# A change to a kernel

A Trainium2 kernel in raw Bass. Each change is traced through the code before it is run; then its result is given, and at the end why.

## The inputs

From the reference program:

~~~python
kernel_name = 'mk_conv_preact_d2_conv_nchw64_r2_cadf5b'
~~~

The reference program's inputs, by name, type and shape:

~~~text
x: float32 [8, 32, 128, 128]
L0_conv_depthwise_weights: float32 [32, 1, 3, 3]
L0_conv_pointwise_weights: float32 [32, 32, 1, 1]
L0_conv_attention_weights: float32 [32, 32]
L0_conv_global_attention_weight: float32 [32, 32]
L1_conv_w_off: float32 [64, 32, 3, 3]
L1_conv_w_conv: float32 [32, 32, 3, 3]
L1_conv_b_conv: float32 [32]
~~~

## The kernel

This version passes the check below. Parts that the changes do not touch are left out, as marked.

~~~python
import concourse.bass as bass
from concourse import mybir
from contextlib import ExitStack
def deformable_preact_kernel(nc, x, dw_w, pw_w, att_w, glob_w, off_w, conv_w, conv_b, out):
    fp32 = mybir.dt.float32
    int32 = mybir.dt.int32
    ALU = mybir.AluOpType
    ACT = mybir.ActivationFunctionType
    AX = mybir.AxisListType.X
    NB, C, H, W = x.shape
    Q = C
    P = 4 * Q
    S = H // 2
    BL = H // 4
    WP = W + 2
    HQ, WQ = H // 2, W // 2
    WQP = WQ + 2
    KR = 8
    NK = HQ // KR
    NG = BL // 4
    CH = KR * WQ
    TAPS = 9
    EPS = 1e-5
# ... lines 24 to 32 stand in the diff
            return ctx.enter_context(nc.sbuf_tensor(name, shape, dt))
        def pb(name, shape):
# ... lines 35 to 42 stand in the diff
        row_wts = [sb(f"row_wts{n}", [P, 2, KR, WQ]) for n in range(2)]
        col_wts = [sb(f"col_wts{n}", [P, KR, 2, WQ]) for n in range(2)]
        dv = [sb(f"dv{n}", [P, KR + 1, WQ]) for n in range(2)]
# ... lines 46 to 49 left out
        side2 = sb("side2", [P, KR, 2, WQ])
        mapped = sb("mapped", [P, 4 * KR, WQ])
        w1_base = sb("w1_base", [P, 3, 2 * C])
        w1 = sb("w1", [P, 3, 2 * C])
        wo_base = sb("wo_base", [P, 3, P])
        wo = [sb(f"wo{n}", [P, 3, P]) for n in range(2)]
        w2_base = sb("w2_base", [P, 3, 2 * C])
        w2 = sb("w2", [P, 3, 2 * C])
        mean_x = sb("mean_x", [P, 1])
# ... lines 59 to 66 stand in the diff
        minus_one = sb("minus_one", [P, 1])
        newton = sb("newton", [Q, 1])
        bias_1 = sb("bias_1", [P, 1])
        bias_o = sb("bias_o", [P, 2])
        bias_2 = sb("bias_2", [P, 1])
        conv_b_col = sb("conv_b_col", [P, 1])
        far = [sb(f"far{n}", [P, NK]) for n in range(2)]
        far_image = sb("far_image", [P, NB])
# ... lines 75 to 101 left out
        mix_t = flat[:, 4030:4062]
        off_ps = [pb(f"off_ps{n}", [P, 2 * CH]) for n in range(2)]
        c1_ps = [pb(f"c1_ps{n}", [P, 4 * W]) for n in range(2)]
# ... lines 105 to 115 stand in the diff
        b1_summed = sem("b1_summed")
        bo_summed = sem("bo_summed")
        b2_summed = sem("b2_summed")
        b1_ready = sem("b1_ready")
        bo_ready = sem("bo_ready")
        b2_ready = sem("b2_ready")
        conv1_done = sem("conv1_done")
        x1_ready = sem("x1_ready")
        off_done = sem("off_done")
        off_used = sem("off_used")
        wts_ready = sem("wts_ready")
        maps_ready = sem("maps_ready")
        centre_ready = sem("centre_ready")
        mapped_ready = sem("mapped_ready")
        side_done = sem("side_done")
        conv2_done = sem("conv2_done")
        out_ready = sem("out_ready")
# ... lines 133 to 151 left out
        def _(sp):
            sp.dma_start(w_off_sb, off_w.rearrange("o c a b -> o (c a b)")).then_inc(s_load, DMA)
            sp.dma_start(w_conv_sb, conv_w.rearrange("o c a b -> o (c a b)")).then_inc(s_load, DMA)
            sp.dma_start(pw_sb, pw_w.rearrange("o c a b -> o (c a b)")).then_inc(s_load, DMA)
            sp.dma_start(soft_in[:, 0, :], att_w).then_inc(s_load, DMA)
            sp.dma_start(soft_in[:, 1, :], glob_w).then_inc(s_load, DMA)
            for j in range(4):
# ... lines 159 to 184 stand in the diff
                        lo = max(lo, 0) if hh == 0 else lo
                        hi = min(hi, HQ - 1) if hh == 1 else hi
                        c0, c1 = (0, WQ + 1) if wh == 0 else (WQ - 1, W)
                        d0 = 1 if wh == 0 else 0
                        q = 2 * wh + hh
                        for odd in range(2):
                            a = lo + (odd - lo) % 2
# ... lines 192 to 198 stand in the diff
                for wh in range(2):
                    for hh in range(2):
                        q = 2 * wh + hh
                        s = (HQ * hh + 2 * KR * dc) // 2
                        for odd in range(2):
                            sp.dma_start(map_pairs[Q + Q * odd:2 * Q + Q * odd, s:s + KR, 1 + WQ * wh:1 + WQ * wh + WQ],
                                         mapped[Q * q:Q * q + Q, base + odd:base + 2 * KR - 1 + odd:2, :])\
                              .then_inc(map_moved[dc], DMA)
                wait_apart(map_moved[dc], MAP_DMAS * DMA * i + 8 * DMA)
                for hh in range(2):
                    s = (HQ * hh + 2 * KR * dc) // 2
                    a = max(s, 1)
                    e = min(s + KR, S - 1)
                    sp.dma_start(map_pairs[3 * Q:P, a - 1:s + KR - 1, 1:W + 1],
# ... lines 213 to 280 stand in the diff
                    for k in range(NK):
                        for band in range(NS):
                            wait_apart(source_used, NK * NS * b + NS * k + band + 1)
                            for q in range(4):
                                for r in range(4):
                                    sp.dma_start(source[Q * q:Q * q + Q, r:BL:4, :],
                                                 x1_rows[0][Q * r:Q * r + Q, 8 * band:8 * band + 8, :])\
                                      .then_inc(source_loaded, DMA)
                        if k % 2 == 1:
# ... lines 290 to 299 stand in the diff
            pe.wait_ge(s_setup["dve"], 2)
            for t in range(TAPS):
# ... lines 302 to 306 left out
            nc.tensor.matmul(c1_ps[0][0:32, 0:32], soft_e[:, 1, :], ident[0:32, 0:32], start=True, stop=True)\
              .then_inc(s_setup["pe"], 1)
            pe.wait_ge(s_setup["dve"], 3)
# ... lines 310 to 322 stand in the diff
                for t in range(2):
                    for kx in range(3):
# ... lines 325 to 331 stand in the diff
                if m == 1:
# ... lines 333 to 339 stand in the diff
                for kx in range(3):
                    last = nc.tensor.matmul(c1_ps[0][:, 0:1], wo[par][:, kx, :], mean_1[par][:, :],
                                            start=(kx == 0), stop=(kx == 2))
                last.then_inc(bo_summed, 1)
            def conv2(i, n):
                if n == 0:
                    pe.wait_ge(b2_ready, i + 1)
                    pe.wait_ge(map_moved[0], MAP_DMAS * DMA * (i + 1))
                if n <= 2:
                    pe.wait_ge(map_moved[n + 1], MAP_DMAS * DMA * (i + 1))
                for m in range(*OUT_STEPS[n]):
                    if m >= 2:
                        pe.wait_ge(out_ready, 8 * i + m - 1)
                    conv_2rows(c2_ps[m % 2], w2, map_pairs, OUT_GROUPS[m]).then_inc(conv2_done, 1)
            def offsets(par, k):
                for n in range(2):
# ... lines 356 to 362 stand in the diff
                    if k == 0:
# ... lines 364 to 391 stand in the diff
                turn(2 * n + 1, 1, True, True)
                turn(2 * n + 2, 0, True, True)
            turn(NB - 1, 1, True, False)
# ... lines 395 to 399 left out
            pe.wait_ge(is_far_ready, 1)
            with pe.If(pe.value_load(is_far[0:1, 0:1], min_val=0, max_val=1) != 0):
# ... lines 402 to 408 stand in the diff
                        pe.wait_ge(halo_x1[half], 4 * DMA * (v + 1))
                    for k in range(NK):
                        pe.wait_ge(off_used, NK * v + k - 1)
                        offsets(0, k)
                    pe.wait_ge(w2_ready, v + 1)
                    pe.wait_ge(out_ready, 8 * v)
                    mean_sum(c2_ps[0], 0, w2, mean_1[0]).then_inc(b2_summed, 1)
# ... lines 416 to 418 left out
        def _(act):
            act.wait_ge(s_setup["dve"], 1)
            for a in range(2):
                nc.scalar.activation(soft_e[:, a, :], soft_in[:, a, :], ACT.Exp, bias=soft_m[:, a:a + 1],
                                     accum_out=soft_s[:, a:a + 1]).then_inc(s_setup["act"], 1)
            def x1_group(i, par, m, prev):
                g = m
                if m == 0:
                    act.wait_ge(b1_summed, i + 1)
# ... lines 428 to 434 stand in the diff
                                     c1_ps[m % 2][:, :].rearrange("p (b w) -> p b w", b=4),
                                     ACT.Identity, bias=bias_1[:, :]).then_inc(x1_ready, 1)
            def offset_biases(i):
                act.wait_ge(bo_summed, i + 1)
                src = c1_ps[0][:, 0:1]
# ... lines 440 to 445 stand in the diff
                    act.wait_ge(side_done, NK * i + k - 1)
                    act.wait_ge(centre_ready, NK * i + k - 1)
                dr = off_ps[k % 2][:, 0:2 * CH:2].rearrange("p (h w) -> p h w", h=KR)
                dc = off_ps[k % 2][:, 1:2 * CH:2].rearrange("p (h w) -> p h w", h=KR)
                n = k % 2
                act.activation(row_wts[n][:, 0, :, :], dr, ACT.Relu, bias=bias_o[:, 0:1])
# ... lines 452 to 457 stand in the diff
                act.activation(off_ps[n][:, :], off_ps[n][:, :], ACT.Relu, bias=minus_one[:, :],
                               accum_out=far[par][:, k:k + 1]).then_inc(off_used, 1)
            def clamp(i, part):
                act.wait_ge(quad_x1[part], 8 * DMA * (i + 1))
                lo, hi = (0, HQ // 2) if part == 0 else (HQ // 2, HQ + 2)
                dst, src = (0, 1) if part == 0 else (HQ + 1, HQ)
                for q in ((0, 2) if part == 0 else (1, 3)):
                    d0 = 1 - q // 2
                    act.activation(x1_quads[Q * q:Q * q + Q, dst, d0:d0 + WQ + 1],
                                   x1_quads[Q * q:Q * q + Q, src, d0:d0 + WQ + 1], ACT.Copy).then_inc(clamped, 1)
                act.wait_ge(clamped, 8 * i + 4 * part + 2)
                act.activation(x1_quads[0:64, lo:hi, 0:1], x1_quads[0:64, lo:hi, 1:2], ACT.Copy).then_inc(clamped, 1)
                act.activation(x1_quads[64:128, lo:hi, WQ + 1:WQ + 2], x1_quads[64:128, lo:hi, WQ:WQ + 1],
                               ACT.Copy).then_inc(clamped, 1)
# ... lines 472 to 487 stand in the diff
                turn(2 * n + 2, 0, True, True)
            turn(NB - 1, 1, True, False)
            act.wait_ge(is_far_ready, 1)
# ... lines 491 to 498 stand in the diff
                    for k in range(NK):
                        act.wait_ge(off_done, NK * v + k + 1)
                        act.wait_ge(mapped_ready, NK * v + k)
                        for a in range(2):
# ... lines 503 to 508 stand in the diff
            pool.memset(centre_tap[:, :], 0.0).then_inc(pool_step, 1)
            pool.memset(minus_one[:, :], -1.0)
            pool.memset(ones[:, :], 1.0)
            pool.wait_ge(pool_step, 2)
            pool.affine_select(out=ident, in_=ident, compare_op=ALU.not_equal, fill=1.0, base=0,
                               pattern=[[-1, 64]], channel_multiplier=1).then_inc(s_setup["pool"], 1)
            pool.affine_select(out=centre_tap[:, :], in_=centre_tap[:, :], compare_op=ALU.not_equal, fill=1.0,
                               base=-Q, pattern=[[-1, 2 * C]], channel_multiplier=1).then_inc(s_setup["pool"], 1)
            pool_base = 2
            def turn(i, prev):
                steps = [0]
                def step(ins):
                    steps[0] += 1
                    ins.then_inc(pool_step, 1)
                def settle(apart=False):
                    pool.wait_ge(pool_step, pool_base + POOL_STEPS * i + steps[0])
                    if apart:
                        pool.sem_inc(pool_step, 1)
                        steps[0] += 1
# ... lines 528 to 572 left out
        def _(dve):
            steps = [0]
            base = [0]
            def step(ins):
                steps[0] += 1
                return ins.then_inc(dve_step, 1)
            def settle(apart=False):
                dve.wait_ge(dve_step, base[0] + steps[0])
                if apart:
                    dve.sem_inc(dve_step, 1)
                    steps[0] += 1
# ... lines 584 to 590 left out
            dve.tensor_scalar(soft_m, soft_r, -1.0, None, ALU.mult).then_inc(s_setup["dve"], 1)
            dve.wait_ge(s_setup["act"], 2)
# ... lines 593 to 597 left out
            for r in range(4):
                step(dve.tensor_copy(att_rep[:, Q * r:Q * r + Q], soft_e[:, 0, :]))
# ... lines 600 to 606 stand in the diff
            dve.tensor_copy(pg, c1_ps[1][0:32, 0:32]).then_inc(s_setup["dve"], 1)
            dve.wait_ge(s_setup["pe"], 3)
            step(dve.tensor_copy(mix_t, c2_ps[0][:, 0:32]))
            settle()
            for rp in range(2):
                for ky in range(3):
# ... lines 613 to 619 left out
                        off_ps[0][p, 192 * ky:192 * ky + 192].rearrange("p (x c o) -> p x o c", x=3, o=2)))
                    step(dve.tensor_copy(w2_base[p, :, C * rp:C * rp + C],
# ... lines 622 to 632 stand in the diff
                    step(dve.tensor_copy(mean[Q * q:Q * q + Q, :], mv[:, 0:1]))
                settle()
                step(dve.tensor_scalar(rs[:, :].bitcast(int32), var_eps[:, :].bitcast(int32), -0.5,
                                       float(0x5f3759df), ALU.mult, ALU.add))
                for _ in range(4):
                    settle()
                    step(dve.tensor_scalar(newton[:, :], rs[:, :], rs[:, :], var_eps[:, :], ALU.mult, ALU.mult))
                    settle()
                    step(dve.tensor_scalar(newton[:, :], newton[:, :], -0.5, 1.5, ALU.mult, ALU.add))
                    settle()
                    step(dve.tensor_tensor(rs[:, :], rs[:, :], newton[:, :], ALU.mult))
                settle()
# ... lines 645 to 680 stand in the diff
            def prepare_conv2(i, par):
                pads(map_pairs, mean_1[par])
# ... lines 683 to 700 stand in the diff
                dve.wait_ge(wts_ready, NK * i + k + 1)
                def both_sides(rows):
                    a = rows
                    return bass.AP(tensor=a.tensor, offset=a.offset,
                                   ap=[list(a.ap[0]), list(a.ap[1]), [1, 2], [1, WQ]])
                def twice(w):
                    return bass.AP(tensor=w.tensor, offset=w.offset,
                                   ap=[list(w.ap[0]), list(w.ap[1]), [0, 2], [1, WQ]])
                step(dve.tensor_tensor(side[:, :, :, :], both_sides(dhv[n][:, 1:KR + 1, 0:WQ]),
# ... lines 710 to 723 stand in the diff
                if k >= 4:
                    dve.wait_ge(map_moved[k // 2 - 2], MAP_DMAS * DMA * (i + 1))
# ... lines 726 to 766 stand in the diff
                steps[0] = 0
                turn(i, par, prev, nxt)
# ... lines 769 to 776 left out
            dve.wait_ge(off_used, NK * NB)
            dve.reduce_max(far_image[:, NB - 1:NB], far[1][:, :], AX).then_inc(far_ready, 1)
# ... lines 779 to 790 left out
            def general_chunk(b, k):
# ... lines 792 to 805 left out
                for band in range(NS):
                    dve.wait_ge(source_loaded, 16 * DMA * (NK * NS * b + NS * k + band + 1))
                    step(dve.memset(dist[:, 0:1, 0:1], 0.0))
                    with dve.Fori(0, 32) as row:
# ... lines 810 to 823 left out
                        dve.tensor_tensor(total, total, term, ALU.add).then_inc(hat_step, 1)
                    dve.wait_ge(hat_step, (((b * NK + k) * NS + band) * 32 + 32) * (4 * W + 6) + 1)
                    dve.sem_inc(source_used, 1)
                dve.sem_inc(mapped_ready, 1)
            dve.wait_ge(is_far_ready, 1)
            with dve.If(dve.value_load(is_far[0:1, 0:1], min_val=0, max_val=1) != 0):
                dve.wait_ge(grid_ready, 9)
                dve.sem_inc(source_used, 1)
                dve.sem_inc(hat_step, 1)
                general_base = start + DVE_STEPS * NB
                with dve.Fori(0, NB) as b:
# ... lines 835 to 849 stand in the diff
_INS = ['x', 'L0_conv_depthwise_weights', 'L0_conv_pointwise_weights', 'L0_conv_attention_weights',
        'L0_conv_global_attention_weight', 'L1_conv_w_off', 'L1_conv_w_conv', 'L1_conv_b_conv']
# ... lines 852 to 869 left out
~~~

## The check

Each version is built for the chip and then run in the instruction-level simulator with its race detector on. The run must end, and the outputs must be finite and agree with the reference within bounds. A version can fail by a data race, a semaphore race, a deadlock, NaN or inf, wrong values, a read of memory that it has not written, or a refusal by the build. The simulator fills memory that was never written with NaN and refuses most reads of bytes that still belong to an earlier tile.

## Change 1, to the kernel above

~~~diff
--- before.py
+++ after.py
@@ -24,9 +24,12 @@
     DMA = 16
     MAP_DMAS = 12
     STORES = 4
-    OUT_GROUPS = [0, 1, 5, 2, 6, 3, 7, 4]
+    X_DMAS = [5, 4]
+    OUT_GROUPS = [0, 1, 5, 2, 3, 4, 6, 7]
     OUT_STEPS = [(0, 1), (1, 3), (3, 5), (5, 8)]
-    STORE_BLOCKS = [(0, 8), (8, 32)]
+    STORE_BLOCKS = [(0, 8), (8, 16), (16, 32)]
+    STORE_AFTER = [2, 5, 8]
+    CONV1_PLAN = [(0, 0), (0, 0), (0, 0), (0, 1), (1, 4), (4, 6), (6, 8), (8, 8)]
     ctx = ExitStack()
     with ctx:
         def sb(name, shape, dt=fp32):
@@ -35,8 +38,7 @@
             return ctx.enter_context(nc.psum_tensor(name, shape, fp32))
         def sem(name):
             return ctx.enter_context(nc.semaphore(name))
-        x_pairs = sb("x_pairs", [P, S + 1, WP])
-        x1_pairs = sb("x1_pairs", [P, S, WP])
+        pairs = [sb(f"pairs{n}", [P, S, WP]) for n in range(2)]
         map_pairs = sb("map_pairs", [P, S, WP])
         x1_rows = [sb(f"x1_rows{n}", [P, BL, W]) for n in range(2)]
         x1_quads = sb("x1_quads", [P, HQ + 2, WQP])
@@ -59,8 +61,9 @@
         mean_1 = [sb(f"mean_1{n}", [P, 1]) for n in range(2)]
         rstd_1 = [sb(f"rstd_1{n}", [P, 1]) for n in range(2)]
         rstd_x = sb("rstd_x", [P, 1])
-        stats = sb("stats", [P, 10, 6])
-        stats_c = side2[0:Q, 0:4, 0, 0:60].rearrange("p q (n s) -> p q n s", s=6)
+        stats_x = sb("stats_x", [P, NG, 6])
+        stats_1 = sb("stats_1", [P, NG, 6])
+        stats_c = side2[0:Q, 0:4, 0, 0:6 * NG].rearrange("p q (n s) -> p q n s", s=6)
         mv = sb("mv", [Q, 2])
         var_eps = sb("var_eps", [Q, 1])
         rs = sb("rs", [Q, 1])
@@ -105,11 +108,11 @@
         c2_ps = [pb(f"c2_ps{n}", [P, 4 * W]) for n in range(2)]
         s_load = sem("weights_loaded")
         s_setup = {e: sem(f"setup_{e}") for e in ("pool", "dve", "act", "pe")}
-        x_loaded = sem("x_loaded")
+        x_loaded = [sem(f"x_loaded{n}") for n in range(2)]
         halo_x1 = [sem(f"x1_pairs_loaded{n}") for n in range(2)]
         quad_x1 = [sem(f"x1_quads_loaded{n}") for n in range(2)]
         map_moved = [sem(f"map_moved{n}") for n in range(4)]
-        stored = [sem(f"stored{n}") for n in range(2)]
+        stored = [sem(f"stored{n}") for n in range(3)]
         w1_ready = sem("w1_ready")
         wo_ready = sem("wo_ready")
         w2_ready = sem("w2_ready")
@@ -159,26 +162,32 @@
                 sp.dma_start(dw_sb[Q * j:Q * j + Q, :], dw_w.rearrange("c o a b -> c (o a b)")).then_inc(s_load, DMA)
                 sp.dma_start(conv_b_col[Q * j:Q * j + Q, :],
                              conv_b.rearrange("(c o) -> c o", o=1)).then_inc(s_load, DMA)
-            def load_x(i):
+            def load_x(i, par, half):
+                base = half * S // 2
                 for j in range(4):
-                    lo, hi = (1 if j == 0 else 0), (S - 1 if j == 3 else S)
+                    lo, hi = base, base + S // 2
+                    if j == 0:
+                        lo = max(lo, 1)
+                    if j == 3:
+                        hi = min(hi, S - 1)
                     first = 2 * lo - 1 + j
                     rows = x[i, :, first:first + 2 * (hi - lo) - 1:2, :]
-                    sp.dma_start(x_pairs[Q * j:Q * j + Q, lo:hi, 1:W + 1], rows).then_inc(x_loaded, DMA)
-                sp.dma_start(x_pairs[0:Q, S:S + 1, 1:W + 1], x[i, :, H - 1:H, :]).then_inc(x_loaded, DMA)
+                    sp.dma_start(pairs[par][Q * j:Q * j + Q, lo:hi, 1:W + 1], rows).then_inc(x_loaded[half], DMA)
+                if half == 0:
+                    sp.dma_start(pairs[par][0:Q, 0:1, 1:W + 1], x[i, :, H - 1:H, :]).then_inc(x_loaded[half], DMA)
             def move_x1_pairs(par, half):
                 lo, hi = half * BL // 2, (half + 1) * BL // 2
                 for odd in range(2):
                     src, dst = (slice(0, 3 * Q), slice(Q, P)) if odd == 0 else (slice(Q, P), slice(0, 3 * Q))
-                    sp.dma_start(x1_pairs[dst, 2 * lo + odd:2 * hi - 1 + odd:2, 1:W + 1],
+                    sp.dma_start(pairs[par][dst, 2 * lo + odd:2 * hi - 1 + odd:2, 1:W + 1],
                                  x1_rows[par][src, lo:hi, :]).then_inc(halo_x1[half], DMA)
                 a = max(lo, 1)
-                sp.dma_start(x1_pairs[0:Q, 2 * a:2 * hi - 1:2, 1:W + 1],
+                sp.dma_start(pairs[par][0:Q, 2 * a:2 * hi - 1:2, 1:W + 1],
                              x1_rows[par][3 * Q:P, a - 1:hi - 1, :]).then_inc(halo_x1[half], DMA)
                 e = min(hi, BL - 1)
-                sp.dma_start(x1_pairs[3 * Q:P, 2 * lo + 1:2 * e:2, 1:W + 1],
+                sp.dma_start(pairs[par][3 * Q:P, 2 * lo + 1:2 * e:2, 1:W + 1],
                              x1_rows[par][0:Q, lo + 1:e + 1, :]).then_inc(halo_x1[half], DMA)
-            def move_x1_quads(half):
+            def move_x1_quads(par, half):
                 for wh in range(2):
                     for hh in range(2):
                         lo, hi = ((-1, HQ // 2 - 2) if half == 0 else (HQ // 2 - 1, HQ))
@@ -192,7 +201,7 @@
                             n = (hi - a) // 2 + 1
                             slot = (HQ * hh + a) // 2
                             sp.dma_start(x1_quads[Q * q:Q * q + Q, a + 1:a + 2 * n:2, d0:d0 + c1 - c0],
-                                         x1_pairs[Q + Q * odd:2 * Q + Q * odd, slot:slot + n, 1 + c0:1 + c1])\
+                                         pairs[par][Q + Q * odd:2 * Q + Q * odd, slot:slot + n, 1 + c0:1 + c1])\
                               .then_inc(quad_x1[half], DMA)
             def move_mapped(i, dc):
                 base = 2 * KR * (dc % 2)
@@ -213,68 +222,79 @@
                                  map_pairs[Q:2 * Q, a:s + KR, 1:W + 1]).then_inc(map_moved[dc], DMA)
                     sp.dma_start(map_pairs[0:Q, s + 1:e + 1, 1:W + 1],
                                  map_pairs[2 * Q:3 * Q, s:e, 1:W + 1]).then_inc(map_moved[dc], DMA)
-            def store(i, par, half):
-                b, e = STORE_BLOCKS[half]
+            def store(i, par, part):
+                b, e = STORE_BLOCKS[part]
                 image = out[i].rearrange("c (b r) w -> c b r w", r=4)
                 for r in range(4):
-                    sp.dma_start(image[:, b:e, r, :], x1_rows[par][Q * r:Q * r + Q, b:e, :]).then_inc(stored[half], DMA)
+                    sp.dma_start(image[:, b:e, r, :], x1_rows[par][Q * r:Q * r + Q, b:e, :]).then_inc(stored[part], DMA)
             def wait_apart(sem_, value):
                 sp.wait_ge(sem_, value)
                 sp.sem_inc(sp_step, 1)
-            def turn(i, par, prev, nxt):
+            def segment(i, par, prev, nxt):
                 if nxt:
-                    wait_apart(conv1_done, 8 * (i + 1))
-                    load_x(i + 1)
-                wait_apart(x1_ready, 8 * (i + 1))
+                    if prev:
+                        wait_apart(off_done, NK * (i - 1) + NK // 2)
+                    else:
+                        for half in range(2):
+                            sp.wait_ge(x_loaded[half], X_DMAS[half] * DMA)
+                    load_x(i + 1, 1 - par, 0)
                 if prev:
-                    wait_apart(off_done, NK * (i - 1) + NK // 2)
+                    wait_apart(mapped_ready, NK * (i - 1) + 4)
+                    move_mapped(i - 1, 1)
+                wait_apart(x1_ready, 8 * i + 5)
                 move_x1_pairs(par, 0)
-                if prev:
-                    wait_apart(off_done, NK * i)
+                wait_apart(x1_ready, 8 * i + 8)
                 move_x1_pairs(par, 1)
                 if prev:
                     wait_apart(centre_ready, NK * (i - 1) + NK // 2)
                 for half in range(2):
                     wait_apart(halo_x1[half], 4 * DMA * (i + 1))
-                move_x1_quads(0)
+                move_x1_quads(par, 0)
                 if prev:
-                    wait_apart(centre_ready, NK * i)
-                move_x1_quads(1)
+                    wait_apart(mapped_ready, NK * (i - 1) + 6)
+                    move_mapped(i - 1, 2)
+                if nxt:
+                    if prev:
+                        wait_apart(off_done, NK * i)
+                    load_x(i + 1, 1 - par, 1)
                 if prev:
                     wait_apart(mapped_ready, NK * i)
                     move_mapped(i - 1, 3)
-                    wait_apart(out_ready, 8 * (i - 1) + 2)
-                    store(i - 1, 1 - par, 0)
+                    wait_apart(centre_ready, NK * i)
+                move_x1_quads(par, 1)
+                if prev:
+                    for part in range(3):
+                        wait_apart(out_ready, 8 * (i - 1) + STORE_AFTER[part])
+                        store(i - 1, 1 - par, part)
                     wait_apart(conv2_done, 8 * i)
-                sp.wait_ge(s_setup["dve"], 5)
-                for dc in range(3):
-                    wait_apart(mapped_ready, NK * i + 2 * dc + 2)
-                    move_mapped(i, dc)
-                    if dc == 1 and prev:
-                        wait_apart(out_ready, 8 * i)
-                        store(i - 1, 1 - par, 1)
-            load_x(0)
-            turn(0, 0, False, True)
+                else:
+                    sp.wait_ge(s_setup["dve"], 5)
+                wait_apart(mapped_ready, NK * i + 2)
+                move_mapped(i, 0)
+            for half in range(2):
+                load_x(0, 0, half)
+            segment(0, 0, False, True)
             with sp.Fori(0, (NB - 2) // 2) as n:
-                turn(2 * n + 1, 1, True, True)
-                turn(2 * n + 2, 0, True, True)
-            turn(NB - 1, 1, True, False)
-            sp.wait_ge(mapped_ready, NK * NB)
-            move_mapped(NB - 1, 3)
-            sp.wait_ge(out_ready, 8 * (NB - 1) + 2)
-            store(NB - 1, 1, 0)
-            sp.wait_ge(out_ready, 8 * NB)
-            store(NB - 1, 1, 1)
-            for half in range(2):
-                sp.wait_ge(stored[half], STORES * DMA * NB)
+                segment(2 * n + 1, 1, True, True)
+                segment(2 * n + 2, 0, True, True)
+            segment(NB - 1, 1, True, False)
+            for dc in (1, 2, 3):
+                sp.wait_ge(mapped_ready, NK * (NB - 1) + 2 * dc + 2)
+                move_mapped(NB - 1, dc)
+            for part in range(3):
+                sp.wait_ge(out_ready, 8 * (NB - 1) + STORE_AFTER[part])
+                store(NB - 1, 1, part)
+            for part in range(3):
+                sp.wait_ge(stored[part], STORES * DMA * NB)
             sp.wait_ge(is_far_ready, 1)
             with sp.If(sp.value_load(is_far[0:1, 0:1], min_val=0, max_val=1) != 0):
                 with sp.Fori(0, NB) as b:
                     v = b + NB
                     wait_apart(conv1_done, 8 * v)
-                    load_x(b)
+                    wait_apart(off_done, NK * v)
+                    for half in range(2):
+                        load_x(b, 0, half)
                     wait_apart(x1_ready, 8 * v + 8)
-                    wait_apart(off_done, NK * v)
                     for half in range(2):
                         move_x1_pairs(0, half)
                     wait_apart(conv2_done, 8 * v)
@@ -290,10 +310,10 @@
                             wait_apart(mapped_ready, NK * v + k + 1)
                             move_mapped(v, k // 2)
                     wait_apart(out_ready, 8 * v + 8)
-                    for half in range(2):
-                        store(b, 0, half)
-                    for half in range(2):
-                        wait_apart(stored[half], STORES * DMA * (v + 1))
+                    for part in range(3):
+                        store(b, 0, part)
+                    for part in range(3):
+                        wait_apart(stored[part], STORES * DMA * (v + 1))
         @block.tensor
         def _(pe):
             pe.wait_ge(s_setup["pool"], 2)
@@ -310,13 +330,13 @@
             nc.tensor.matmul(c1_ps[1][0:32, 0:32], pw_sb, glob_t, start=True, stop=True).then_inc(s_setup["pe"], 1)
             pe.wait_ge(s_setup["dve"], 4)
             nc.tensor.matmul(c2_ps[0][:, 0:32], att_rep, pg, start=True, stop=True).then_inc(s_setup["pe"], 1)
-            def conv_2rows(bank, weights, pairs, g):
+            def conv_2rows(bank, weights, rows, g):
                 last = None
                 for kx in range(3):
                     for t in range(2):
                         s = 8 * g + t
                         last = nc.tensor.matmul(bank[64 * t:64 * t + 64, :], weights[:, kx, :],
-                                                pairs[:, s:s + 7:2, kx:kx + W], start=(kx == 0), stop=(kx == 2))
+                                                rows[:, s:s + 7:2, kx:kx + W], start=(kx == 0), stop=(kx == 2))
                 return last
             def mean_sum(bank, col, weights, mean):
                 last = None
@@ -325,7 +345,7 @@
                         last = nc.tensor.matmul(bank[64 * t:64 * t + 64, col:col + 1], weights[:, kx, :], mean[:, :],
                                                 start=(kx == 0), stop=(kx == 2))
                 return last
-            def conv1(i, m):
+            def conv1(i, par, m):
                 if m == 0:
                     pe.wait_ge(w1_ready, i + 1)
                     mean_sum(c1_ps[1], 0, w1, mean_x).then_inc(b1_summed, 1)
@@ -333,7 +353,7 @@
                     pe.wait_ge(b1_ready, i + 1)
                 if m >= 2:
                     pe.wait_ge(x1_ready, 8 * i + m - 1)
-                conv_2rows(c1_ps[m % 2], w1, x_pairs, m).then_inc(conv1_done, 1)
+                conv_2rows(c1_ps[m % 2], w1, pairs[par], m).then_inc(conv1_done, 1)
             def offsets_bias(i, par):
                 pe.wait_ge(wo_ready, i + 1)
                 pe.wait_ge(x1_ready, 8 * i + 8)
@@ -356,7 +376,7 @@
                     for kx in range(3):
                         s = KR * k + 4 * n
                         last = nc.tensor.matmul(off_ps[k % 2][:, CH * n:CH * n + CH], wo[par][:, kx, :],
-                                                x1_pairs[:, s:s + 4, kx:kx + W], start=(kx == 0), stop=(kx == 2))
+                                                pairs[par][:, s:s + 4, kx:kx + W], start=(kx == 0), stop=(kx == 2))
                 last.then_inc(off_done, 1)
             def turn(i, par, prev, nxt):
                 for k in range(NK):
@@ -364,28 +384,23 @@
                         pe.wait_ge(bo_ready, i + 1)
                     if k % 4 == 0:
                         pe.wait_ge(halo_x1[k // 4], 4 * DMA * (i + 1))
-                    if k >= 2:
-                        pe.wait_ge(off_used, NK * i + k - 1)
-                    elif prev:
+                    if prev or k >= 2:
                         pe.wait_ge(off_used, NK * i + k - 1)
                     offsets(par, k)
-                    if k == 0 and prev:
-                        conv2(i - 1, 1)
-                    if k == 2 and prev:
-                        conv2(i - 1, 2)
-                    if k == 3 and prev:
-                        conv2(i - 1, 3)
-                    if k == 6:
+                    if k in (0, 2, 3) and prev:
+                        conv2(i - 1, {0: 1, 2: 2, 3: 3}[k])
+                    if k == 5:
                         pe.wait_ge(w2_ready, i + 1)
                         mean_sum(c2_ps[0], 0, w2, mean_1[par]).then_inc(b2_summed, 1)
+                    if nxt:
+                        for m in range(*CONV1_PLAN[k]):
+                            conv1(i + 1, 1 - par, m)
+                    if k == 6:
                         conv2(i, 0)
-                    if 3 <= k <= 6 and nxt:
-                        conv1(i + 1, 2 * (k - 3))
-                        conv1(i + 1, 2 * (k - 3) + 1)
                 if nxt:
                     offsets_bias(i + 1, 1 - par)
             for m in range(NG):
-                conv1(0, m)
+                conv1(0, 0, m)
             offsets_bias(0, 0)
             turn(0, 0, False, True)
             with pe.Fori(0, (NB - 2) // 2) as n:
@@ -402,7 +417,7 @@
                 with pe.Fori(0, NB) as b:
                     v = b + NB
                     for m in range(NG):
-                        conv1(v, m)
+                        conv1(v, 0, m)
                     offsets_bias(v, 0)
                     pe.wait_ge(bo_ready, v + 1)
                     for half in range(2):
@@ -428,7 +443,7 @@
                     nc.scalar.activation(bias_1[:, :], c1_ps[1][:, 0:1], ACT.Identity, bias=mean_x[:, :],
                                          scale=-1.0).then_inc(b1_ready, 1)
                     act.wait_ge(b1_ready, i + 1)
-                if prev and m in (0, 2):
+                if prev and m in (0, 2, 4):
                     act.wait_ge(stored[m // 2], STORES * DMA * (i - 1))
                 act.wait_ge(conv1_done, 8 * i + m + 1)
                 nc.scalar.activation(x1_rows[par][:, 4 * g:4 * g + 4, :],
@@ -440,6 +455,10 @@
                 act.activation(bias_o[:, 0:1], src, ACT.Copy, scale=-1.0)
                 act.activation(bias_o[:, 1:2], src, ACT.Copy).then_inc(bo_ready, 1)
                 act.wait_ge(bo_ready, i + 1)
+            def conv2_bias(i):
+                act.wait_ge(b2_summed, i + 1)
+                act.activation(bias_2[:, :], c2_ps[0][:, 0:1], ACT.Identity, bias=conv_b_col[:, :],
+                               scale=-1.0).then_inc(b2_ready, 1)
             def weights(i, par, k, prev):
                 act.wait_ge(off_done, NK * i + k + 1)
                 if prev or k >= 2:
@@ -452,6 +471,8 @@
                 act.activation(row_wts[n][:, 1, :, :], dr, ACT.Relu, bias=bias_o[:, 1:2], scale=-1.0)
                 act.activation(col_wts[n][:, :, 0, :], dc, ACT.Relu, bias=bias_o[:, 1:2], scale=-1.0)
                 act.activation(col_wts[n][:, :, 1, :], dc, ACT.Relu, bias=bias_o[:, 0:1]).then_inc(wts_ready, 1)
+            def sum_far(i, par, k):
+                n = k % 2
                 act.wait_ge(wts_ready, NK * i + k + 1)
                 act.activation(off_ps[n][:, :], off_ps[n][:, :], ACT.Abs, bias=bias_o[:, 0:1]).then_inc(abs_ready, 1)
                 act.wait_ge(abs_ready, NK * i + k + 1)
@@ -472,16 +493,23 @@
             def turn(i, par, prev, nxt):
                 for k in range(NK):
                     weights(i, par, k, prev)
-                    if k in (0, 2):
-                        clamp(i, k // 2)
-                    if 3 <= k <= 6 and nxt:
-                        x1_group(i + 1, 1 - par, 2 * (k - 3), prev)
-                        x1_group(i + 1, 1 - par, 2 * (k - 3) + 1, prev)
+                    if k == 5:
+                        conv2_bias(i)
+                    groups = list(range(*CONV1_PLAN[k])) if nxt else []
+                    for m in groups[:1]:
+                        x1_group(i + 1, 1 - par, m, prev)
+                    sum_far(i, par, k)
+                    for m in groups[1:]:
+                        x1_group(i + 1, 1 - par, m, prev)
+                    if k == 2:
+                        clamp(i, 1)
                 if nxt:
                     offset_biases(i + 1)
+                    clamp(i + 1, 0)
             for m in range(NG):
                 x1_group(0, 0, m, False)
             offset_biases(0)
+            clamp(0, 0)
             turn(0, 0, False, True)
             with act.Fori(0, (NB - 2) // 2) as n:
                 turn(2 * n + 1, 1, True, True)
@@ -491,8 +519,8 @@
             with act.If(act.value_load(is_far[0:1, 0:1], min_val=0, max_val=1) != 0):
                 with act.Fori(0, NB) as b:
                     v = b + NB
-                    for half in range(2):
-                        act.wait_ge(stored[half], STORES * DMA * v)
+                    for part in range(3):
+                        act.wait_ge(stored[part], STORES * DMA * v)
                     for m in range(NG):
                         x1_group(v, 0, m, False)
                     offset_biases(v)
@@ -503,6 +531,8 @@
                             d = off_ps[k % 2][:, a:2 * CH:2].rearrange("p (h w) -> p h w", h=KR)
                             last = act.activation(coord[:, a, :, :], d, ACT.Identity, bias=bias_o[:, 0:1])
                         last.then_inc(off_used, 1)
+                        if k == 0:
+                            conv2_bias(v)
         @block.gpsimd
         def _(pool):
             pool.memset(ident, 0.0).then_inc(pool_step, 1)
@@ -600,7 +630,7 @@
             for w in (w1_base, wo_base, w2_base):
                 step(dve.memset(w[:, :, :], 0.0))
             settle()
-            dve.memset(x_pairs[0:Q, 0:1, :], 0.0).then_inc(s_setup["dve"], 1)
+            dve.sem_inc(s_setup["dve"], 1)
             dve.wait_ge(s_setup["pe"], 1)
             dve.tensor_copy(glob_t, c1_ps[0][0:32, 0:32]).then_inc(s_setup["dve"], 1)
             dve.wait_ge(s_setup["pe"], 2)
@@ -622,11 +652,11 @@
                                          off_ps[1][p, 96 * ky:96 * ky + 96].rearrange("p (x c) -> p x c", x=3)))
             settle()
             dve.sem_inc(s_setup["dve"], 1)
-            def norm(n_stats, mean, rstd):
+            def norm(stats, mean, rstd):
                 for q in range(4):
-                    step(dve.tensor_copy(stats_c[:, q, 0:n_stats, :], stats[Q * q:Q * q + Q, 0:n_stats, :]))
+                    step(dve.tensor_copy(stats_c[:, q, :, :], stats[Q * q:Q * q + Q, :, :]))
                 settle(apart=True)
-                step(dve.bn_aggr(mv[:, :], stats_c[:, :, 0:n_stats, :]))
+                step(dve.bn_aggr(mv[:, :], stats_c[:, :, :, :]))
                 settle()
                 step(dve.tensor_scalar(var_eps[:, :], mv[:, 1:2], EPS, None, ALU.add))
                 for q in range(4):
@@ -645,36 +675,29 @@
                 for q in range(4):
                     step(dve.tensor_copy(rstd[Q * q:Q * q + Q, :], rs[:, :]))
                 settle()
-            def pads(pairs, mean):
-                step(dve.tensor_copy(pairs[:, 0:S, 0:WP:WP - 1], mean[:, :].unsqueeze(2).broadcast_to([P, S, 2])))
-                step(dve.tensor_copy(pairs[0:Q, 0, 1:W + 1], mean[0:Q, :].broadcast_to([Q, W])))
-                step(dve.tensor_copy(pairs[3 * Q:P, S - 1, 1:W + 1], mean[3 * Q:P, :].broadcast_to([Q, W])))
-            def x_stats(i):
-                dve.wait_ge(x_loaded, 5 * DMA * (i + 1))
-                step(dve.bn_stats(stats[:, 0, :], x_pairs[:, 0, 1:W + 1]))
-                step(dve.bn_stats(stats[:, 1, :], x_pairs[:, 2:7:2, 1:W + 1]))
-                for g in range(1, NG):
-                    step(dve.bn_stats(stats[:, g + 1, :], x_pairs[:, 8 * g:8 * g + 7:2, 1:W + 1]))
-                settle()
-                step(dve.bn_stats(stats[0:Q, 0, :], x_pairs[0:Q, S, 1:W + 1]))
-                settle()
-                norm(NG + 1, mean_x, rstd_x)
-                pads(x_pairs, mean_x)
+            def pads(rows, mean):
+                step(dve.tensor_copy(rows[:, :, 0:WP:WP - 1], mean[:, :].unsqueeze(2).broadcast_to([P, S, 2])))
+                step(dve.tensor_copy(rows[0:Q, 0, 1:W + 1], mean[0:Q, :].broadcast_to([Q, W])))
+                step(dve.tensor_copy(rows[3 * Q:P, S - 1, 1:W + 1], mean[3 * Q:P, :].broadcast_to([Q, W])))
+            def x_stats(i, par, half):
+                dve.wait_ge(x_loaded[half], X_DMAS[half] * DMA * (i + 1))
+                for g in range(NG // 2 * half, NG // 2 * (half + 1)):
+                    step(dve.bn_stats(stats_x[:, g, :], pairs[par][:, 8 * g:8 * g + 7:2, 1:W + 1]))
+            def x_norm(par):
+                settle()
+                norm(stats_x, mean_x, rstd_x)
+                pads(pairs[par], mean_x)
                 step(dve.tensor_scalar(w1[:, :, :], w1_base[:, :, :], rstd_x[:, :], None, ALU.mult))
                 settle()
                 dve.tensor_tensor(w1[:, 1, :], w1[:, 1, :], centre_tap[:, :], ALU.add).then_inc(w1_ready, 1)
             def x1_stats(i, par, m):
                 g = m
                 dve.wait_ge(x1_ready, 8 * i + m + 1)
-                step(dve.bn_stats(stats[:, m, :], x1_rows[par][:, 4 * g:4 * g + 4, :]))
-            def x1_norm(i, par):
-                settle()
-                norm(NG, mean_1[par], rstd_1[par])
-                if isinstance(i, int) and i == 0:
-                    pass
-                else:
-                    dve.wait_ge(off_done, NK * i)
-                pads(x1_pairs, mean_1[par])
+                step(dve.bn_stats(stats_1[:, m, :], x1_rows[par][:, 4 * g:4 * g + 4, :]))
+            def x1_norm(par):
+                settle()
+                norm(stats_1, mean_1[par], rstd_1[par])
+                pads(pairs[par], mean_1[par])
                 settle()
                 dve.tensor_scalar(wo[par][:, :, :], wo_base[:, :, :], rstd_1[par][:, :], None, ALU.mult)\
                    .then_inc(wo_ready, 1)
@@ -683,18 +706,19 @@
                 settle()
                 dve.tensor_scalar(w2[:, :, :], w2_base[:, :, :], rstd_1[par][:, :], None, ALU.mult)\
                    .then_inc(w2_ready, 1)
-            def conv2_bias(i):
-                dve.wait_ge(b2_summed, i + 1)
-                dve.tensor_tensor(bias_2[:, :], conv_b_col[:, :], c2_ps[0][:, 0:1], ALU.subtract).then_inc(b2_ready, 1)
-                dve.wait_ge(b2_ready, i + 1)
+            def add_group(i, par, m):
+                g = OUT_GROUPS[m]
+                rows = x1_rows[par][:, 4 * g:4 * g + 4, :]
+                dve.wait_ge(conv2_done, 8 * i + m + 1)
+                dve.scalar_tensor_tensor(rows, c2_ps[m % 2][:, :].rearrange("p (b w) -> p b w", b=4), bias_2[:, :],
+                                         rows, ALU.add, ALU.add).then_inc(out_ready, 1)
             def add_conv2(i, par, n):
                 for m in range(*OUT_STEPS[n]):
-                    g = OUT_GROUPS[m]
-                    rows = x1_rows[par][:, 4 * g:4 * g + 4, :]
-                    dve.wait_ge(conv2_done, 8 * i + m + 1)
-                    dve.scalar_tensor_tensor(rows, c2_ps[m % 2][:, :].rearrange("p (b w) -> p b w", b=4), bias_2[:, :],
-                                             rows, ALU.add, ALU.add).then_inc(out_ready, 1)
-            def deform(i, k):
+                    add_group(i, par, m)
+            def deform(i, k, between):
+                def other():
+                    if between:
+                        between.pop(0)()
                 n = k % 2
                 dve.wait_ge(mapped_ready, NK * i + k)
                 dve.wait_ge(maps_ready, NK * i + k + 1)
@@ -710,14 +734,18 @@
                                        twice(row_wts[n][:, 0, :, :]), ALU.mult))
                 step(dve.tensor_tensor(side2[:, :, :, :], both_sides(dhv[n][:, 0:KR, 0:WQ]),
                                        twice(row_wts[n][:, 1, :, :]), ALU.mult))
+                other()
                 settle()
                 step(dve.tensor_tensor(side[:, :, :, :], side[:, :, :, :], side2[:, :, :, :], ALU.subtract))
+                other()
                 settle()
                 step(dve.tensor_tensor(side[:, :, :, :], side[:, :, :, :], both_sides(dh[n][:, 1:KR + 1, 0:WQ]),
                                        ALU.add))
+                other()
                 settle()
                 dve.tensor_tensor(side[:, :, :, :], side[:, :, :, :], col_wts[n][:, :, :, :], ALU.mult)\
                    .then_inc(side_done, 1)
+                other()
                 dve.wait_ge(side_done, NK * i + k + 1)
                 dve.wait_ge(centre_ready, NK * i + k + 1)
                 ring = mapped[:, KR * (k % 4):KR * (k % 4) + KR, :]
@@ -726,41 +754,47 @@
                 elif not (isinstance(i, int) and i == 0):
                     dve.wait_ge(map_moved[k // 2 + 2], MAP_DMAS * DMA * i)
                 step(dve.tensor_tensor(ring, centre[n][:, :, :], side[:, :, 0, :], ALU.subtract))
+                other()
                 settle()
                 dve.tensor_tensor(ring, ring, side[:, :, 1, :], ALU.add).then_inc(mapped_ready, 1)
+                while between:
+                    other()
             def turn(i, par, prev, nxt):
-                for k in range(NK):
-                    if k == 0 and nxt:
-                        x_stats(i + 1)
-                    if k == 1 and prev:
-                        add_conv2(i - 1, 1 - par, 1)
-                    if k == 2 and prev:
-                        dve.wait_ge(off_used, NK * i)
-                        step(dve.reduce_max(far_image[:, bass.ds(i - 1, 1)], far[1 - par][:, :], AX))
-                    if k == 3 and prev:
-                        add_conv2(i - 1, 1 - par, 2)
-                    if k == 4:
-                        if prev:
-                            add_conv2(i - 1, 1 - par, 3)
-                        prepare_conv2(i, par)
-                    if k >= 4 and nxt:
-                        x1_stats(i + 1, 1 - par, 2 * (k - 4))
-                        x1_stats(i + 1, 1 - par, 2 * (k - 4) + 1)
-                    if k == 6:
-                        conv2_bias(i)
-                    if k == 7:
-                        add_conv2(i, par, 0)
-                        if nxt:
-                            x1_norm(i + 1, 1 - par)
-                    deform(i, k)
+                def adds(n):
+                    return [lambda m=m: add_group(i - 1, 1 - par, m) for m in range(*OUT_STEPS[n])] if prev else []
+                def stats(m):
+                    return [lambda m=m: x1_stats(i + 1, 1 - par, m)] if nxt else []
+                if nxt:
+                    x_stats(i + 1, 1 - par, 0)
+                deform(i, 0, adds(1))
+                if nxt:
+                    x_stats(i + 1, 1 - par, 1)
+                    x_norm(1 - par)
+                deform(i, 1, [])
+                if prev:
+                    dve.wait_ge(off_used, NK * i)
+                    step(dve.reduce_max(far_image[:, bass.ds(i - 1, 1)], far[1 - par][:, :], AX))
+                deform(i, 2, adds(2))
+                deform(i, 3, adds(3))
+                prepare_conv2(i, par)
+                deform(i, 4, stats(0) + stats(1) + stats(2))
+                deform(i, 5, stats(3) + stats(4) + stats(5))
+                if nxt:
+                    x1_stats(i + 1, 1 - par, 6)
+                    x1_stats(i + 1, 1 - par, 7)
+                    x1_norm(1 - par)
+                deform(i, 6, [])
+                deform(i, 7, [lambda: add_group(i, par, 0)])
             def fill(upto):
                 assert steps[0] <= upto, (steps[0], upto)
                 if steps[0] < upto:
                     dve.sem_inc(dve_step, upto - steps[0])
-            x_stats(0)
+            for half in range(2):
+                x_stats(0, 0, half)
+            x_norm(0)
             for m in range(NG):
                 x1_stats(0, 0, m)
-            x1_norm(0, 0)
+            x1_norm(0)
             start = steps[0]
             def counted_turn(i, par, prev, nxt):
                 base[0] = start + DVE_STEPS * i
@@ -835,15 +869,16 @@
                     v = b + NB
                     base[0] = general_base + GENERAL_STEPS * b
                     steps[0] = 0
-                    x_stats(v)
+                    for half in range(2):
+                        x_stats(v, 0, half)
+                    x_norm(0)
                     for m in range(NG):
                         x1_stats(v, 0, m)
-                    x1_norm(v, 0)
+                    x1_norm(0)
                     dve.wait_ge(out_ready, 8 * v)
                     prepare_conv2(v, 0)
                     for k in range(NK):
                         general_chunk(b, k)
-                    conv2_bias(v)
                     for n in range(4):
                         add_conv2(v, 0, n)
                     fill(GENERAL_STEPS)
~~~

### Trace

**1. Hunks in order.**
- Constants: `X_DMAS`, new `OUT_GROUPS`, three `STORE_BLOCKS`, `STORE_AFTER`, `CONV1_PLAN`.
- Buffers: `x_pairs` and `x1_pairs` become `pairs[0..1]`. `stats` splits into `stats_x` and `stats_1`. `x_loaded` becomes two semaphores, `stored` three.
- SP: `load_x` goes by halves; `move_x1_pairs` and `move_x1_quads` use `pairs[par]`; `segment` replaces `turn`; the far path is adjusted.
- - PE: `conv1` and `offsets` read `pairs[par]`; conv1 and mean_sum move between chunks.
- ACT: a wait on `stored[2]`; new `conv2_bias`; `sum_far` split off; `clamp(i+1, 0)` moved to the end of the turn; `conv2_bias(v)` at k == 0 of the far path.
- DVE: a memset becomes `sem_inc`; statistics by halves; adds and statistics run inside `deform`.

**2. Sizes and x statistics.** Eight groups (`NG = BL // 4`, `CONV1_PLAN` up to 8) give BL=32, H=128, S=64, HQ=64, NK=8. `load_x` half 0 issues 5 DMAs, half 1 issues 4, matching `X_DMAS`. For j=0, slots 1..31 take 31 rows from row 1; for j=3 in half 1, slots 32..62 take rows 66..126. The statistics read even slots, rows 4b-1+j. Row -1 is replaced by row 127 in `pairs[par][0:Q, 0:1]`, so every row counts once. `pads` then overwrites that slot and fills slot 63 of quad 3, which was never loaded, before `w1_ready`. No unwritten read here.

**3. x1 over x in one buffer.** `move_x1_pairs(par, 0)` writes slots 0..31 and reads blocks up to 16, which is in group 4. `wait_apart(x1_ready, 8 * i + 5)` means groups 0..4 were evacuated, so conv1 has finished with slots 0..39. Half 1 waits for 8. The x1 `pads` touch columns 0 and W+1, quad 0 slot 0 and quad 3 slot 63, none of which the moves write. `bo_ready` follows `wo_ready`, so offsets see the pads.

**4. Stores and output order.** Parts 0, 1, 2 hold groups 0-1, 2-3, 4-7. The order 0,1,5,2,3,4,6,7 has these finished after 2, 5 and 8 adds. ACT waits on `stored[m // 2]` at m = 0, 2, 4, before each part's first group. conv2 n=1 needs map chunks up to 2 for groups 1 and 5; n=2 waits for chunk 3, and groups 2 and 3 need no more.

**5. Could the main turns deadlock?** PE at k=6 runs conv1 groups 6 and 7 before `conv2(i, 0)`, which needs `map_moved[1]`. SP issues that early in segment i+1, after `off_done` 8i+4 and `mapped_ready` 8i+4; both precede it. ACT's `conv2_bias` at k=5 needs PE's mean_sum at k=5, which needs `w2_ready` from before `deform(i, 4)`. Groups 4 and 5 follow on ACT, and `deform(i, 5)` needs no later groups. At k=3, conv2 m=7 needs the m=5 add in `deform(i, 3)`, whose weights ACT issues before blocking on group 0. No cycle on this path.

**6. PSUM and bias_2.** ACT reads `c2_ps[0]` after `b2_summed`; `conv2(i, 0)` overwrites it after `b2_ready`. The earlier adds that read `bias_2` precede `w2_ready`, which precedes `b2_summed`. Scale -1 with bias `conv_b_col` equals the old subtraction.

**7. Who still reads `pairs[1 - par]` when `load_x(i + 1, 1 - par, 0)` writes slots 0..31?** Two readers: offsets of image i-1, chunks 0..3, closed by `off_done` 8(i-1)+4; and `move_x1_quads` of image i-1. For half 1 of the latter, lo=31. With hh=0, odd=0: a=32, slots 16..32 of partitions 32..63; odd=1: a=31, slots 15..31 of partitions 64..95. These overlap the load's target bytes. SP never waits on `quad_x1[1]`; the only wait is ACT's in `clamp(i, 1)`.

**8. Middle trip, segment i ≥ 2.** Segment i-1 issued those quad reads, then waited `out_ready` for the eighth add of image i-2. That add runs inside `deform(i-1, 3)`, after `wts_ready` 8(i-1)+4. ACT gives that increment in `weights` at k=3, after `clamp(i-1, 1)` at k=2 has waited on `quad_x1[1]`. The order holds.

**9. First trip, segment 1.** Segment 0 has prev False, so the store loop is absent. After `move_x1_quads(0, 1)` SP waits for setup, `mapped_ready` 2 and, inside `move_mapped(0, 0)`, `map_moved[0]` 128, then in segment 1 for `off_done` 4, and issues `load_x(2, 0, 0)` over `pairs[0]`.
- `off_done` 4 needs `off_used` 2, from `sum_far` at k=1.
- `mapped_ready` 2 needs weights 0 and 1 and Pool's maps 0 and 1.
- `clamp(0, 1)` comes after `sum_far` at k=2, so neither chain passes it.

The Pool body is left out, but chunks 0 and 1 need only upper `x1_quads` rows. The removed code had `wait_apart(x1_ready, 8 * (i + 1))` before overwriting `x1_pairs`; those groups came at ACT k≥3, after `clamp(0, 1)`, which supplied the order.

Does the shared SP queue close it? The Trainium skill's DMA page says nothing orders DMAs across the 16 engines, and that the completion semaphore is the author's ordering. The read (32 partitions from SBUF) and the write (32 partitions from DRAM) have no such wait between them. On printed lines this is an unordered read and overwrite of `pairs[0][32:96, 15:32]`.

**10. Far path.** ACT calls `conv2_bias(v)` at k == 0, after `off_used` 8v+1, and waits on `b2_summed`. PE raises that only after all eight `offsets(0, k)`, and k=3 waits `off_used` 8v+2, which ACT gives at k=1. That is a cycle, but it sits behind `is_far`, whose value on the drawn inputs is not shown and which is read only after the main turns.

**11. Weighing.** The overwrite in segment 1 comes first and does not depend on the data; a detector that follows semaphores should report it. In time the quad reads are issued well before chunk 3, so values would probably survive, and a detector that trusts queue order would let it through. The far-path cycle comes later and only if taken. The forecast is a data race.

Verdict before the run: it fails with a data race (chance of passing: 42 in 100).

### Result

The version passed the check.

## Why change 1 passed

A near version failed with a semaphore race:

~~~text
SemaphoreRace: DVE (I-4222) waits for semaphore $105 x_loaded0 >= 80, which can be met by SP (I-65) (incremented it to 16), SP (I-66) (incremented it to 32), SP (I-67) (incremented it to 48), SP (I-68) (incremented it to 64), SP (I-69) (incremented it to 80) and also by SP (I-74) (incremented it to 96), SP (I-75) (incremented it to 112), SP (I-76) (incremented it to 128), SP (I-77) (incremented it to 144), SP (I-78) (incremented it to 160): on hardware the wait may pass after either.
~~~

From that version to this one:

~~~diff
--- before.py
+++ after.py
@@ -235,4 +235,7 @@
                     if prev:
                         wait_apart(off_done, NK * (i - 1) + NK // 2)
+                    else:
+                        for half in range(2):
+                            sp.wait_ge(x_loaded[half], X_DMAS[half] * DMA)
                     load_x(i + 1, 1 - par, 0)
                 if prev:
~~~

The easiest place to break is the prefetch in segment 0. `load_x(0, 0, half)` is followed at once by `segment(0, 0, False, True)`, which issues `load_x(1, 1, 0)` on the same semaphore `x_loaded[0]`.

The two loads fill different buffers, so the data do not collide; the counts do. DVE waits for `X_DMAS[0] * DMA` = 80. In the near version nothing held SP back, so image 0's increments (I-65 to I-69) and image 1's (I-74 to I-78) were in flight together and could both meet that wait.

The added `else` branch makes SP wait for 80 on `x_loaded[0]` and 64 on `x_loaded[1]` before it issues the next load. The rule is in the message and in the Trainium skill's DMA page: two DMAs in flight on one semaphore can satisfy a wait before the first has landed.

Later trips need no such line. SP has already waited for `mapped_ready` at `NK * i + 2`, and DVE reaches that increment, in `deform(i, 1, [])`, only after both `x_stats(i + 1, ...)` waits. Half 1 in segment 0 follows `x1_ready` 8, hence the first `x_stats`.

The trace in hindsight. Step 9 went wrong. It took the missing semaphore between `move_x1_quads(0, 1)` and `load_x(2, 0, 0)` as a race. Both are DMAs issued by SP, and the checker reported nothing; likely it orders them by queue, or by Pool lines that are not printed. The step cited only the clauses about different engines and the completion semaphore. The same page says that on one engine's queue a later completion guarantees that earlier descriptors have finished reading, which bears on a write after a read. Whether the two transfers share engines for those partitions was not checked, and the pass settles nothing about the chip. Step 11 built its forecast of a data race on step 9, so it fell with it.

On the `x_loaded` counts, step 2 checked only that `X_DMAS` matches the number of DMAs. No step asked whether two loads could be in flight on `x_loaded[0]`, or visited the `else` branch that prevents it.

Step 10's cycle stands in the passing version: `conv2_bias(v)` at `k == 0` waits for `b2_summed`, which PE raises after all eight `offsets(0, k)`. That branch is likely not taken on these inputs; not run.

To carry over. When a change prefetches the next load on a semaphore that is counted cumulatively, check that the issuer has waited for the previous load's full count, or for something that follows it, even when the loads fill different buffers. For a later DMA overwriting what an earlier one reads on the same issuing queue, the lack of a semaphore in the printed lines did not mean that this checker would report a race; unprinted Pool lines may supply the order.
